# A change to a kernel

A Trainium2 kernel in Tile. Each change is traced through the code before it is run; then its result is given, and at the end why.

## The inputs

From the reference program:

~~~python
kernel_name = 'mk_xattn_ffn_d1_seqx_r4_750c02'
~~~

The reference program's inputs, by name, type and shape:

~~~text
x: float32 [16, 128, 512]
ctx_2048: float32 [16, 128, 512]
L0_xattn_w_in: float32 [384, 128]
L0_xattn_b_in: float32 [384]
L0_xattn_w_out: float32 [128, 128]
L0_xattn_b_out: float32 [128]
L0_xattn_w_ct: float32 [128, 128]
L0_xattn_b_ct: float32 [128]
L0_ffn_Wr: float32 [16, 512]
L0_ffn_bias: float32 [16]
L0_ffn_Wg: float32 [16, 512, 256]
L0_ffn_Wu: float32 [16, 512, 256]
L0_ffn_Wd: float32 [16, 256, 512]
L0_ffn_sWg: float32 [512, 256]
L0_ffn_sWu: float32 [512, 256]
L0_ffn_sWd: float32 [256, 512]
~~~

## The kernel

This version passes the check below.

~~~python
import heapq
import itertools
from contextlib import ExitStack
import concourse.bass as bass
import concourse.tile as tile
from concourse import mybir
from concourse.masks import make_identity
from concourse._compat import with_exitstack
F32 = mybir.dt.float32
F32R = mybir.dt.float32r
BF16 = mybir.dt.bfloat16
I32 = mybir.dt.int32
AF = mybir.ActivationFunctionType
ALU = mybir.AluOpType
AX = mybir.AxisListType
PSUM = bass.MemoryType.PSUM
P = 128
BAND = 64
HEADS = 8
TOPK = 2
MASK = -1e30
LN_EPS = 1e-5
W_EPS = 1e-9
CAPACITY = (512, 448, 416, 384, 352, 320, 320, 288, 272, 256, 256, 256, 224, 208, 192, 160)
@with_exitstack
def xattn_moe_kernel(
    ctx: ExitStack,
    tc: tile.TileContext,
    x: bass.AP,
    enc: bass.AP,
    w_inT: bass.AP,
    b_in: bass.AP,
    w_outT: bass.AP,
    b_out: bass.AP,
    w_ct: bass.AP,
    b_ct: bass.AP,
    wrT: bass.AP,
    r_bias: bass.AP,
    Wg: bass.AP,
    Wu: bass.AP,
    Wd: bass.AP,
    sWg: bass.AP,
    sWu: bass.AP,
    sWd: bass.AP,
    out: bass.AP,
):
    nc = tc.nc
    V = nc.vector
    N, E, T = x.shape
    assert E == P and T == 4 * P
    D = E // HEADS
    B = BAND
    NB = T // B
    NP = HEADS // 2
    SCALE = 1.0 / D**0.5
    NX, H, I = Wg.shape
    HC, IC = H // P, I // P
    GR = 4
    NG = N // GR
    ROWS = N * P
    WX = H + 4
    CAPS = CAPACITY
    NT = [-(-c // P) for c in CAPS]
    NTM = max(NT)
    FAR = float(1 << 20)
    parts = [(0, 0), (0, 1), (0, 2), (1, 0), (1, 1), (2, 0)]
    NS = len(parts) * D
    const = ctx.enter_context(tc.tile_pool(name="const", bufs=1))
    f2 = ctx.enter_context(tc.tile_pool(name="f2", bufs=2))
    yp = ctx.enter_context(tc.tile_pool(name="yp", bufs=3))
    fp = ctx.enter_context(tc.tile_pool(name="fp", bufs=1))
    raws = ctx.enter_context(tc.tile_pool(name="raw", bufs=4))
    wa = ctx.enter_context(tc.tile_pool(name="wa", bufs=1))
    early = ctx.enter_context(ExitStack())
    sk = early.enter_context(tc.tile_pool(name="sk", bufs=1))
    ap = early.enter_context(tc.tile_pool(name="ap", bufs=4))
    xp = early.enter_context(tc.tile_pool(name="xp", bufs=5))
    dr = ctx.enter_context(tc.tile_pool(name="dr", bufs=1, space=bass.MemoryType.DRAM))
    dr2 = ctx.enter_context(tc.tile_pool(name="dr2", bufs=2, space=bass.MemoryType.DRAM))
    xrows = dr.tile([ROWS, WX], F32, tag="xrows", name="xrows")
    def f32(t):
        return t.bitcast(F32)
    acc = {}
    def load_x(n):
        acc[n] = xp.tile([P, T], F32, tag="x", name=f"x{n}")
        nc.sync.dma_start(acc[n], x[n])
    wi = const.tile([P, 3 * E], F32, tag="wi", name="wi")
    wo = const.tile([P, E], F32, tag="wo", name="wo")
    wc = const.tile([P, E], F32, tag="wc", name="wc")
    wr = const.tile([P, HC, NX], F32, tag="wr", name="wr")
    bin_ = const.tile([P, 3], F32, tag="bin", name="bin")
    bo = const.tile([P, 1], F32, tag="bo", name="bo")
    bc = const.tile([P, 1], F32, tag="bc", name="bc")
    rb = const.tile([P, NX], F32, tag="rb", name="rb")
    load_x(0)
    nc.scalar.dma_start(wi, w_inT)
    nc.scalar.dma_start(bin_, b_in.rearrange("(k p) -> p k", p=P))
    nc.scalar.dma_start(wo, w_outT)
    nc.scalar.dma_start(wc, w_ct)
    nc.scalar.dma_start(bo, b_out.rearrange("(p k) -> p k", k=1))
    nc.scalar.dma_start(bc, b_ct.rearrange("(p k) -> p k", k=1))
    nc.scalar.dma_start(wr, wrT.rearrange("(c p) e -> p c e", p=P))
    nc.scalar.dma_start(rb, r_bias.partition_broadcast(P))
    ident = const.tile([P, P], F32, tag="ident", name="ident")
    make_identity(nc, ident)
    identb = const.tile([P, P], BF16, tag="identb", name="identb")
    V.tensor_copy(identb, ident)
    keep = const.tile([P, 2, B], F32, tag="keep", name="keep")
    nc.gpsimd.memset(keep, 1.0)
    for g in range(2):
        rows = slice(B * g, B * (g + 1))
        nc.gpsimd.affine_select(
            out=keep[rows, 0, :], in_=keep[rows, 0, :], compare_op=ALU.is_ge, fill=0.0,
            base=0, pattern=[[1, B]], channel_multiplier=-1,
        )
        nc.gpsimd.affine_select(
            out=keep[rows, 1, :], in_=keep[rows, 1, :], compare_op=ALU.is_ge, fill=0.0,
            base=0, pattern=[[-1, B]], channel_multiplier=1,
        )
    hide = const.tile([P, 2, B], BF16, tag="hide", name="hide")
    V.tensor_scalar(hide, keep, -1.0, -MASK, ALU.add, ALU.mult)
    onesb = const.tile([P, 2 * D], F32, tag="onesb", name="onesb")
    V.memset(onesb, 0.0)
    for g in range(2):
        V.memset(onesb[B * g : B * (g + 1), D * g : D * (g + 1)], 1.0)
    rank = const.tile([P, NX], F32, tag="rank", name="rank")
    iota = const.tile([P, NX], F32, tag="iota", name="iota")
    for k in range(NX):
        nc.gpsimd.memset(rank[:, k : k + 1], float(NX - k))
        nc.gpsimd.memset(iota[:, k : k + 1], float(k))
    mhalf = const.tile([P, N], F32, tag="mhalf", name="mhalf")
    nc.gpsimd.memset(mhalf, -0.5)
    upper = const.tile([P, P], BF16, tag="upper", name="upper")
    nc.gpsimd.memset(upper, 1.0)
    nc.gpsimd.affine_select(
        out=upper, in_=upper, compare_op=ALU.is_gt, fill=0.0,
        base=0, pattern=[[1, P]], channel_multiplier=-1,
    )
    ones = const.tile([P, P], BF16, tag="ones", name="ones")
    nc.gpsimd.memset(ones, 1.0)
    numi = const.tile([P, P], I32, tag="numi", name="numi")
    nc.gpsimd.iota(numi, pattern=[[1, P]], base=0, channel_multiplier=0)
    nums = const.tile([P, P], F32, tag="nums", name="nums")
    V.tensor_copy(nums, numi)
    pidi = const.tile([P, 1], I32, tag="pidi", name="pidi")
    nc.gpsimd.iota(pidi, pattern=[[0, 1]], base=0, channel_multiplier=1)
    pid = const.tile([P, 1], F32, tag="pid", name="pid")
    V.tensor_copy(pid, pidi)
    tok = const.tile([P, N], F32, tag="tok", name="tok")
    tile1 = const.tile([P, TOPK, N], F32, tag="tile1", name="tile1")
    jp = const.tile([P, NTM], F32, tag="jp", name="jp")
    for n in range(N):
        V.tensor_scalar(tok[:, n : n + 1], pid, float(P * n), None, ALU.add)
        nc.gpsimd.memset(tile1[:, :, n : n + 1], float(n + 1))
    for j in range(NTM):
        V.tensor_scalar(jp[:, j : j + 1], pid, float(P * j), None, ALU.add)
    trash = const.tile([P, NTM], F32, tag="trash", name="trash")
    V.tensor_scalar(trash, jp, float(ROWS), None, ALU.add)
    stack = const.tile([2 * NX, NX], F32, tag="stack", name="stack")
    make_identity(nc, stack[0:NX, :])
    nc.sync.dma_start(stack[NX : 2 * NX, :], stack[0:NX, :])
    wr2 = const.tile([P, HC, 2 * NX], F32R, tag="wr2", name="wr2")
    cnt = const.tile([P, NX], F32, tag="cnt", name="cnt")
    hot0 = const.tile([P, NX], F32, tag="hot0", name="hot0")
    e0 = const.tile([P, 1], F32, tag="e0", name="e0")
    e0i = const.tile([P, 1], I32, tag="e0i", name="e0i")
    mv1 = const.tile([P, N, 2], F32, tag="mv1", name="mv1")
    mv2 = const.tile([P, N, 2], F32, tag="mv2", name="mv2")
    rs1 = const.tile([P, N], F32, tag="rs1", name="rs1")
    rs2 = const.tile([P, N], F32, tag="rs2", name="rs2")
    def stats(src, mv, rs, n):
        s6 = f2.tile([P, 6], F32, tag="st", name="st")
        V.bn_stats(s6, src)
        V.bn_aggr(mv[:, n, :], s6)
        yield 0.7
        one = slice(n, n + 1)
        nc.gpsimd.tensor_scalar(rs[:, one], mv[:, n, 1:2], LN_EPS, None, ALU.add)
        nc.gpsimd.tensor_tensor(rs[:, one], rs[:, one], mhalf[:, 0:1], ALU.pow)
    def normalise(dst, src, mv, rs, n):
        V.tensor_scalar(dst, src, mv[:, n, 0:1], rs[:, n : n + 1], ALU.subtract, ALU.mult)
    pool = {}
    WN = HC * I
    def load(k, *mats):
        raw = [raws.tile([P, WN], F32, tag="raw", name=f"raw{k}_{j}") for j in range(3)]
        for t, w in zip(raw, mats):
            nc.sync.dma_start(t.rearrange("p (c i) -> p c i", i=w.shape[-1]), w)
        return raw
    def load_dyn(k, ap):
        v = nc.values_load(
            ap, engines=(mybir.EngineType.SP,), min_val=0, max_val=NX - 1,
            skip_runtime_bounds_check_because="the number of an expert: a sum over a one-hot row",
        )
        return load(
            k, Wg[bass.ds(v, 1)].rearrange("o (c p) i -> p (o c) i", p=P),
            Wu[bass.ds(v, 1)].rearrange("o (c p) i -> p (o c) i", p=P),
            Wd[bass.ds(v, 1)].rearrange("o (c p) h -> p (o c) h", p=P),
        )
    def split_w(pool, k, raw, engines):
        hi = pool.tile([P, 3 * WN], F32R, tag="whi", name=f"whi{k}")
        lo = pool.tile([P, 3 * WN], F32R, tag="wlo", name=f"wlo{k}")
        for j in range(3):
            s = slice(WN * j, WN * (j + 1))
            nc.scalar.copy(hi[:, s], raw[j])
            engines[j].tensor_tensor(lo[:, s], raw[j], f32(hi[:, s]), ALU.subtract)
        return hi, lo
    def views(w):
        return (
            w[:, 0:WN].rearrange("p (c i) -> p c i", c=HC),
            w[:, WN : 2 * WN].rearrange("p (c i) -> p c i", c=HC),
            w[:, 2 * WN :].rearrange("p (c h) -> p c h", c=IC),
        )
    def turn(px, hi, lo, src, m, cols):
        for c in range(HC):
            nc.tensor.transpose(px[:, c, 0:m], src[0:m, P * c : P * (c + 1)], ident[0:m, 0:m])
        yield 0.7
        nc.scalar.copy(hi[:, :, cols], px[:, :, 0:m])
        yield 0.7
        V.tensor_tensor(lo[:, :, cols], px[:, :, 0:m], f32(hi[:, :, cols]), ALU.subtract)
    live = {}
    def weave(*processes):
        queue = [(at, i, p) for i, (at, p) in enumerate(processes)]
        heapq.heapify(queue)
        serial = itertools.count(len(queue))
        while queue:
            at, i, p = heapq.heappop(queue)
            for wait in p:
                if isinstance(wait, (int, float)):
                    heapq.heappush(queue, (at + wait, i, p))
                    break
                heapq.heappush(queue, (at, next(serial), wait))
    def up(name, bank, w, x, n, h, after=None):
        whi, wlo = views(w[0]), views(w[1])
        xhi, xlo = x
        hhi, hlo = h
        for i in range(IC):
            ic = slice(P * i, P * (i + 1))
            ps = []
            for j in range(2):
                ps.append(bank(f"gu{name}_{i}_{j}")[:, 0:n])
                steps = [(a, b, c) for c in range(HC) for a, b in ((whi, xhi), (whi, xlo), (wlo, xhi))]
                for s, (a, b, c) in enumerate(steps):
                    nc.tensor.matmul(
                        ps[j], a[j][:, c, ic], b[:, c, 0:n], start=(s == 0), stop=(s == len(steps) - 1)
                    )
                    if s % 4 == 3:
                        yield 0.9
                if j == 0:
                    ht = pool["x"].tile([P, T], F32, tag="h", name=f"h{name}_{i}")[:, 0:n]
                    silu = nc.scalar.activation(ht, ps[0], AF.Silu)
                    if after is not None:
                        with tc.issue_after(silu.ins):
                            after()
            V.tensor_tensor(ht, ht, ps[1], ALU.mult)
            yield 0.7
            nc.scalar.copy(hhi[:, i, 0:n], ht)
            yield 0.7
            V.tensor_tensor(hlo[:, i, 0:n], ht, f32(hhi[:, i, 0:n]), ALU.subtract)
    def new_h(name):
        return (
            pool["x"].tile([P, IC, T], F32R, tag="hhi", name=f"hhi{name}"),
            pool["x"].tile([P, IC, T], F32R, tag="hlo", name=f"hlo{name}"),
        )
    def down(py, w, h, lo, m):
        whi, wlo = views(w[0])[2], views(w[1])[2]
        hhi, hlo = h
        steps = [(a, b, i) for i in range(IC) for a, b in ((hhi, whi), (hhi, wlo), (hlo, whi))]
        for s, (a, b, i) in enumerate(steps):
            nc.tensor.matmul(
                py[0:m, :], a[:, i, lo : lo + m], b[:, i, :],
                start=(s == 0), stop=(s == len(steps) - 1),
            )
    def clear():
        zero = yp.tile([P, H], F32, tag="y", name="zero")
        nc.gpsimd.memset(zero, 0.0)
        for j in range(NTM):
            nc.sync.dma_start(out[ROWS + P * j : ROWS + P * (j + 1), :], zero)
        yield 1.0
    hot = fp.tile([P, TOPK, N, NX], F32, tag="hot", name="hot")
    place = fp.tile([P, 2, TOPK, N], F32, tag="place", name="place")
    sel = fp.tile([P, N, NX], BF16, tag="sel", name="sel")
    run = fp.tile([P, N + 1, NX], BF16, tag="run", name="run")
    tag4 = fp.tile([P, N, 4], F32, tag="tag4", name="tag4")
    table = fp.tile([P, 2, NX * NTM], F32, tag="table", name="table")
    V.memset(run[:, 0, :], 0.0)
    def over(t, shape, axis):
        if len(t.shape) == 2 and axis == 1:
            t = t.rearrange("p (o e) -> p o e", o=1)
        elif len(t.shape) == 2:
            t = t.rearrange("p (n o) -> p n o", o=1)
        return t.to_broadcast(shape)
    def route(b, bank, xhi, xlo):
        g0 = slice(GR * b, GR * (b + 1))
        S3 = [P, GR, NX]
        pl = bank(f"pl{b}")
        for c in range(HC):
            nc.tensor.matmul(pl[0 : 2 * NX], wr2[:, c, :], xhi[:, c, :], start=(c == 0), stop=False)
            nc.tensor.matmul(
                pl[0 : 2 * NX], wr2[:, c, :], xlo[:, c, :], start=False, stop=(c == HC - 1)
            )
        yield 2.0
        lt = pool["x"].tile([2 * NX, GR * P], F32, tag="lt", name=f"lt{b}")
        nc.scalar.copy(lt, pl[0 : 2 * NX])
        yield 1.0
        pt = bank(f"pt{b}")[:, 0 : GR * NX].rearrange("p (n e) -> p n e", n=GR)
        for i in range(GR):
            nc.tensor.matmul(pt[:, i, :], lt[:, P * i : P * (i + 1)], stack, start=True, stop=True)
        yield 1.0
        def wide(name, dt=F32):
            return f2.tile(S3, dt, tag=name, name=f"{name}{b}")
        def thin(name, dt=F32):
            return f2.tile([P, GR], dt, tag=name, name=f"{name}{b}")
        lg, pb, key, tmp = wide("lg"), wide("pb"), thin("key"), wide("tmp")
        val = [thin("val0"), thin("val1")]
        tot = thin("tot")
        rankb = over(rank, S3, 1)
        V.tensor_tensor(lg, pt, over(rb, S3, 1), ALU.add)
        V.tensor_reduce(tot, lg, AX.X, ALU.max)
        V.tensor_tensor(lg, lg, over(tot, S3, 2), ALU.subtract)
        yield 0.5
        nc.scalar.activation(pb, lg, AF.Exp)
        yield 0.8
        V.tensor_reduce(tot, pb, AX.X, ALU.add)
        V.reciprocal(tot, tot)
        V.tensor_tensor(pb, pb, over(tot, S3, 2), ALU.mult)
        for k in range(TOPK):
            yield 0.4
            V.tensor_reduce(val[k], pb, AX.X, ALU.max)
            V.tensor_tensor(tmp, pb, over(val[k], S3, 2), ALU.is_equal)
            V.tensor_tensor(tmp, tmp, rankb, ALU.mult)
            yield 0.4
            V.tensor_reduce(key, tmp, AX.X, ALU.max)
            V.tensor_tensor(hot[:, k, g0, :], rankb, over(key, S3, 2), ALU.is_equal)
            if k == 0:
                V.tensor_scalar(tag4[:, g0, 1], key, -1.0, float(NX), ALU.mult, ALU.add)
                V.scalar_tensor_tensor(pb, hot[:, 0, g0, :], -2.0, pb, ALU.mult, ALU.add)
        yield 0.4
        V.tensor_tensor(tot, val[0], val[1], ALU.add)
        V.tensor_scalar(tot, tot, W_EPS, None, ALU.add)
        V.reciprocal(tot, tot)
        for k in range(TOPK):
            V.tensor_tensor(tag4[:, g0, 2 + k], val[k], tot, ALU.mult)
        V.tensor_copy(tag4[:, g0, 0], tok[:, g0])
        nc.sync.dma_start(
            xrows[P * GR * b : P * GR * (b + 1), H:].rearrange("(n p) w -> p n w", p=P),
            tag4[:, g0, :],
        )
        yield 0.4
        V.tensor_tensor(sel[:, g0, :], hot[:, 0, g0, :], hot[:, 1, g0, :], ALU.add)
        for n in range(GR * b, GR * (b + 1)):
            nc.gpsimd.tensor_tensor(run[:, n + 1, :], run[:, n, :], sel[:, n, :], ALU.add)
        yield 2.0
        pp = bank(f"pp{b}")[:, 0 : GR * NX].rearrange("p (n e) -> p n e", n=GR)
        nc.tensor.matmul(pp, upper, sel[:, g0, :], start=True, stop=False)
        nc.tensor.matmul(pp, ones, run[:, g0, :], start=False, stop=True)
        yield 0.6
        pos = f2.tile([P, TOPK, GR], F32, tag="pos", name=f"pos{b}")
        posi = f2.tile([P, TOPK, GR], I32, tag="posi", name=f"posi{b}")
        pari = f2.tile([P, 2, TOPK, GR], I32, tag="pari", name=f"pari{b}")
        for k in range(TOPK):
            V.tensor_tensor(tmp, hot[:, k, g0, :], pp, ALU.mult)
            V.tensor_reduce(pos[:, k, :], tmp, AX.X, ALU.add)
        yield 0.4
        V.tensor_copy(posi, pos)
        V.tensor_scalar(pari[:, 0], posi, 7, None, ALU.logical_shift_right)
        V.tensor_scalar(pari[:, 1], posi, P - 1, None, ALU.bitwise_and)
        for j in range(2):
            V.tensor_copy(place[:, j, :, g0], pari[:, j])
        row1 = pool["x"].tile([P, TOPK, GR, P], BF16, tag="row1", name=f"row1_{b}")
        til1 = f2.tile([P, TOPK, GR, NTM], F32, tag="til1", name=f"til1_{b}")
        both = pool["x"].tile([P, TOPK, GR, 2, NX * NTM], BF16, tag="both", name=f"both{b}")
        one = pool["x"].tile([P, GR, NX, NTM], F32, tag="one", name=f"one{b}")
        for k in range(TOPK):
            yield 0.6
            V.tensor_tensor(
                row1[:, k], over(nums, [P, GR, P], 1), over(place[:, 1, k, g0], [P, GR, P], 2),
                ALU.is_equal,
            )
            V.tensor_tensor(
                til1[:, k], over(iota[:, 0:NTM], [P, GR, NTM], 1),
                over(place[:, 0, k, g0], [P, GR, NTM], 2), ALU.is_equal,
            )
            yield 0.6
            V.tensor_tensor(
                one,
                hot[:, k, g0, :].rearrange("p n (e o) -> p n e o", o=1).to_broadcast([P, GR, NX, NTM]),
                til1[:, k].rearrange("p n (o j) -> p n o j", o=1).to_broadcast([P, GR, NX, NTM]),
                ALU.mult,
            )
            yield 0.6
            flat = one.rearrange("p n e j -> p n (e j)")
            V.tensor_tensor(
                both[:, k, :, 0, :], flat, over(tile1[:, k, g0], [P, GR, NX * NTM], 2), ALU.mult
            )
            V.tensor_scalar(both[:, k, :, 1, :], flat, pid, None, ALU.mult)
        yield 1.5
        ptab = bank(f"tab{b}")[:, 0 : 2 * NX * NTM]
        for s in range(TOPK * GR):
            nc.tensor.matmul(
                ptab, row1.rearrange("p k n r -> p (k n) r")[:, s, :],
                both.rearrange("p k n t c -> p (k n) (t c)")[:, s, :],
                start=(s == 0), stop=(s == TOPK * GR - 1),
            )
        yield 1.2
        flat = table.rearrange("p t c -> p (t c)")
        if b == 0:
            V.tensor_copy(flat, ptab)
        else:
            V.tensor_tensor(flat, ptab, flat, ALU.add)
    pool["x"] = early.enter_context(tc.tile_pool(name="ax", bufs=1))
    a1 = early.enter_context(tc.tile_pool(name="a1", bufs=1))
    a2 = early.enter_context(tc.tile_pool(name="a2", bufs=2))
    ps_s = early.enter_context(tc.tile_pool(name="ps_s", bufs=4, space=PSUM))
    ps_o = early.enter_context(tc.tile_pool(name="ps_o", bufs=1, space=PSUM))
    ps_m = early.enter_context(tc.tile_pool(name="ps_m", bufs=2, space=PSUM))
    def exp_ln():
        nc.scalar.preload_act_table_set("natural_log_exp_and_others")
    LATE = 3
    xts = {
        (b, i): dr.tile([P, HC * GR * P], F32, tag=f"xt{-b}_{i}", name=f"xt{-b}_{i}")
        for b in range(-LATE, 0) for i in range(2)
    }
    exp_ln()
    NST = 3
    qst, kst = {}, {}
    for i in (1, 2, 0):
        qst[i] = sk.tile([P, HEADS, T], BF16, tag=f"q{i}", name=f"qst{i}")
        kst[i] = sk.tile([P, HEADS, T], BF16, tag=f"k{i}", name=f"kst{i}")
    vbs = [sk.tile([P, NB, NP, 2 * D], F32, tag=f"v{i}", name=f"vb{i}") for i in range(2)]
    for t in kst.values():
        for i in range(2):
            nc.sync.dma_start(
                t[NS + i : NS + i + 1].rearrange("o h (a c) -> o (h a) c", c=P),
                ones[0 : HEADS * T // P, :],
            )
    for t in vbs:
        for g in range(2):
            nc.gpsimd.memset(t[B * g : B * (g + 1), :, :, D * (1 - g) : D * (2 - g)], 0.0)
    def bank(name):
        return ps_m.tile([P, T], F32, tag="m", name=name)
    V.tensor_copy(wr2[:, :, 0:NX], wr)
    V.tensor_tensor(wr2[:, :, NX:], wr, f32(wr2[:, :, 0:NX]), ALU.subtract)
    bo2 = const.tile([P, 1], F32, tag="bo2", name="bo2")
    won = const.tile([P, E], F32, tag="won", name="won")
    V.tensor_scalar(won, wo, -1.0, None, ALU.mult)
    pb = bank("pb")[:, 0:1]
    nc.tensor.matmul(pb, wo, bin_[:, 2:3], start=True, stop=True)
    V.tensor_tensor(bo2, pb, bo, ALU.add)
    def fetch_x(n):
        load_x(n)
        yield 1.0
    def split_shared():
        raw = load(
            "s", sWg.rearrange("(c p) i -> p c i", p=P), sWu.rearrange("(c p) i -> p c i", p=P),
            sWd.rearrange("(c p) h -> p c h", p=P),
        )
        yield 10.0
        live["sw"] = split_w(wa, "s", raw, (nc.gpsimd,) * 3)
    def project(n):
        xn = a2.tile([P, T], F32, tag="xn", name=f"xn{n}")
        live["xn", n] = xn
        yield from stats(acc[n], mv1, rs1, n)
        yield 1.2 * SLACK
        normalise(xn, acc[n], mv1, rs1, n)
        yield 1.0 * SLACK
        for which in range(2):
            ps = bank(f"p{which}{n}")
            nc.tensor.matmul(ps, wi[:, E * which : E * (which + 1)], xn, start=True, stop=True)
            yield 1.0 * SLACK
            b3 = a1.tile([P, 3, T], BF16, tag=f"b{which}", name=f"b{which}_{n}")
            r = a1.tile([P, T], F32, tag="r", name=f"r{which}_{n}")
            bias = bin_[:, which : which + 1]
            nc.scalar.activation(b3[:, 0], ps, AF.Identity, bias=bias)
            yield 0.8 * SLACK
            V.scalar_tensor_tensor(r, ps, bias, b3[:, 0], ALU.add, ALU.subtract)
            yield 0.9 * SLACK
            nc.scalar.copy(b3[:, 1], r)
            yield 0.8 * SLACK
            V.tensor_tensor(b3[:, 2], r, b3[:, 1], ALU.subtract)
            sp = dr2.tile([3, D, HEADS * T], BF16, tag=f"sp{which}", name=f"sp{which}_{n}")
            nc.sync.dma_start(sp.rearrange("r d (h t) -> (d h) r t", h=HEADS), b3)
            dst = (qst, kst)[which][n % NST].rearrange("p h t -> p (h t)")
            for r, m in ((0, 3), (3, 2), (5, 1)):
                if which == 0:
                    src = sp[(0, 3, 5).index(r)]
                    src = src.rearrange("(o d) f -> o d f", o=1).to_broadcast([m, D, HEADS * T])
                else:
                    src = sp[0:m].rearrange("r d f -> (r d) f")
                nc.sync.dma_start(dst[D * r : D * (r + m)], src)
    def values(n):
        xn = live.pop(("xn", n))
        pv = bank(f"pv{n}").rearrange("p (b c) -> p b c", b=NB)
        wv = wi[:, 2 * E :].rearrange("p (j g d) -> p g j d", g=2, d=D)
        for b in range(NB):
            for g in range(2):
                nc.tensor.matmul(
                    pv[B * g : B * (g + 1), b, :], xn[:, B * b : B * (b + 1)], wv[:, g],
                    start=True, stop=True,
                )
        yield 1.5
        vb = vbs[n % 2]
        for g in range(2):
            rows = slice(B * g, B * (g + 1))
            nc.scalar.copy(
                vb[rows, :, :, D * g : D * (g + 1)],
                pv[rows].rearrange("p b (j d) -> p b j d", d=D),
            )
            yield 0.6
    def window(b):
        return (B if b == 0 else 0), (2 * B if b == NB - 1 else 3 * B)
    def maxima(n):
        mx = a2.tile([P, NP, NB], F32, tag="mx", name=f"mx{n}")
        q, k = qst[n % NST], kst[n % NST]
        for b in range(NB):
            lo, hi = window(b)
            k0 = B * (b - 1)
            for u in range(2):
                ps = ps_s.tile([P, 2, 3 * B], F32, tag="s", name=f"s{n}_{b}_{u}")
                for i in range(2):
                    for g in range(2):
                        h = NP * g + 2 * u + i
                        nc.tensor.matmul(
                            ps[B * g : B * (g + 1), i, lo:hi], q[0:NS, h, B * b : B * (b + 1)],
                            k[0:NS, h, k0 + lo : k0 + hi], start=(i == 0), stop=False,
                            skip_group_check=True,
                        )
                for s in range(2):
                    if (s == 0 and b == 0) or (s == 1 and b == NB - 1):
                        continue
                    nc.tensor.matmul(
                        ps[:, :, 2 * B * s : 2 * B * s + B], identb,
                        hide[:, s : s + 1, :].to_broadcast([P, 2, B]), start=False, stop=True,
                        skip_group_check=True,
                    )
                V.tensor_reduce(mx[:, 2 * u : 2 * u + 2, b], ps[:, :, lo:hi], AX.X, ALU.max)
                yield PACE_M
        yield 0.6
        pm = bank(f"pm{n}")[0 : NB * NP, 0:P]
        nc.tensor.transpose(pm, mx.rearrange("p j b -> p (j b)"), ident)
        yield 0.5
        mb = a2.tile([NB * NP, 2, P], BF16, tag="mb", name=f"mb{n}")
        V.tensor_scalar(mb[:, 0], pm, -1.0, None, ALU.mult)
        V.scalar_tensor_tensor(mb[:, 1], pm, -1.0, mb[:, 0], ALU.mult, ALU.subtract)
        for i in range(2):
            for g in range(2):
                nc.sync.dma_start(
                    q[NS + i : NS + i + 1, NP * g : NP * (g + 1), :].rearrange(
                        "o j (b q) -> o (j b) q", q=B
                    ),
                    mb[:, i, B * g : B * (g + 1)],
                )
    def weigh(n):
        q, k = qst[n % NST], kst[n % NST]
        for b in range(NB):
            lo, hi = window(b)
            q0 = B * (b - 1)
            pt = ap.tile([P, NP, 3 * B], F32, tag="pt", name=f"pt{n}_{b}")
            live["pt", n, b] = pt
            for u in range(2):
                ps = ps_s.tile([P, 2, 3 * B], F32, tag="s", name=f"t{n}_{b}_{u}")
                for i in range(2):
                    for g in range(2):
                        h = NP * g + 2 * u + i
                        nc.tensor.matmul(
                            ps[B * g : B * (g + 1), i, lo:hi],
                            k[0 : NS + 2, h, B * b : B * (b + 1)],
                            q[0 : NS + 2, h, q0 + lo : q0 + hi], start=True, stop=True,
                        )
                nc.scalar.activation(
                    pt[:, 2 * u : 2 * u + 2, lo:hi], ps[:, :, lo:hi], AF.Exp, scale=SCALE
                )
                yield PACE / (2 * NB) if u == 0 else 0
            for s in range(2):
                if (s == 0 and b == 0) or (s == 1 and b == NB - 1):
                    continue
                side = pt[:, :, 2 * B * s : 2 * B * s + B]
                nc.gpsimd.tensor_tensor(
                    side, side, keep[:, s : s + 1, :].to_broadcast([P, NP, B]), ALU.mult
                )
            yield PACE / (2 * NB)
    def attend(n):
        o = ps_o.tile([P, T], F32, tag="o", name=f"o{n}")
        z = ps_o.tile([P, T], F32, tag="z", name=f"z{n}")
        vb = vbs[n % 2]
        for b in range(NB):
            lo, hi = window(b)
            q0 = B * (b - 1)
            pt = live.pop(("pt", n, b))
            for ps, w in ((o, vb[:, b]), (z, None)):
                for j in range(NP):
                    nc.tensor.matmul(
                        ps[2 * D * j : 2 * D * (j + 1), q0 + lo : q0 + hi],
                        onesb if w is None else w[:, j, :], pt[:, j, lo:hi],
                        start=(b == 0), stop=(b == NB - 1), skip_group_check=True,
                    )
                yield PACE / (2 * NB)
        yield 0.8 * SLACK
        rec = a2.tile([P, T], F32, tag="rec", name=f"rec{n}")
        nc.scalar.activation(rec, z, AF.Ln)
        yield 0.6 * SLACK
        nc.scalar.activation(rec, rec, AF.Exp, scale=-1.0)
        ec = a1.tile([P, T], F32, tag="ec", name=f"ec{n}")
        nc.sync.dma_start(ec, enc[n])
        yield 1.0 * SLACK
        y = a2.tile([P, T], F32, tag="yg", name=f"yg{n}")
        V.tensor_tensor(y, z, rec, ALU.mult)
        yield 0.7 * SLACK
        V.tensor_tensor(rec, o, rec, ALU.mult)
        yield 0.7 * SLACK
        V.scalar_tensor_tensor(rec, y, -2.0, rec, ALU.add, ALU.mult)
        yield 1.2 * SLACK
        pz = bank(f"pz{n}")
        nc.tensor.matmul(pz, won, rec, start=True, stop=True)
        yield 1.2 * SLACK
        nc.scalar.activation(y, pz, AF.Relu, bias=bo2)
        yield 0.9 * SLACK
        V.tensor_tensor(y, y, ec, ALU.mult)
        yield 1.2 * SLACK
        pc = bank(f"pc{n}")
        nc.tensor.matmul(pc, wc, y, start=True, stop=True)
        yield 1.2 * SLACK
        V.scalar_tensor_tensor(acc[n], pc, bc, acc[n], ALU.add, ALU.add)
        yield 0.7 * SLACK
        yield from stats(acc[n], mv2, rs2, n)
        yield 1.5 * SLACK
        i, b = n % GR, n // GR
        if i == 0:
            live["xt", b] = (
                pool["x"].tile([P, HC, GR * P], F32R, tag="xhi", name=f"xhi{b}"),
                pool["x"].tile([P, HC, GR * P], F32R, tag="xlo", name=f"xlo{b}"),
            )
        xr = a1.tile([P, H], F32, tag="xr", name=f"xr{n}")
        normalise(xr, acc[n], mv2, rs2, n)
        nc.sync.dma_start(xrows[P * n : P * (n + 1), 0:H], xr)
        nc.sync.dma_start(out[P * n : P * (n + 1), :], acc[n])
        yield 0.8 * SLACK
        px = bank(f"px{n}").rearrange("p (c m) -> p c m", c=HC)
        yield from turn(px, *live["xt", b], xr, P, slice(P * i, P * (i + 1)))
        if i == GR - 1:
            yield 1.0
            yield routes(b)
            if b < NG - LATE:
                yield 4.0
                yield shared(b)
            else:
                for i in range(2):
                    nc.sync.dma_start(xts[b - NG, i], f32(live["xt", b][i]).rearrange("p c t -> p (c t)"))
    def routes(b):
        yield from route(b, bank, *live["xt", b])
        if b == NG - 2:
            pf = bank("pf")[:, 0:NX]
            nc.tensor.matmul(pf, ones, run[:, N - GR, :], start=True, stop=True)
            yield 1.0
            f1, f2_ = (f2.tile([P, NX], F32, tag=t, name=t) for t in ("f1", "f2"))
            V.scalar_tensor_tensor(f1, pf, float(NX), rank, ALU.mult, ALU.add)
            V.tensor_reduce(e0, f1, AX.X, ALU.max)
            V.tensor_scalar(hot0, f1, e0, None, ALU.is_equal)
            V.tensor_tensor(f2_, hot0, iota, ALU.mult)
            V.tensor_reduce(e0, f2_, AX.X, ALU.add)
            V.tensor_copy(e0i, e0)
            yield 2.0
            live["raw0"] = load_dyn(0, e0i[0:1, :])
    def add_shared(n, py):
        ys = yp.tile([P, H], F32, tag="y", name=f"ysb{n}")
        nc.scalar.copy(ys, py)
        nc.gpsimd.dma_start(out[P * n : P * (n + 1), :], ys, accum_op=ALU.add)
    def shared(b):
        h = new_h(f"s{b}")
        yield from up(f"s{b}", bank, live["sw"], live.pop(("xt", b)), GR * P, h, exp_ln)
        yield 1.0
        for m in range(GR):
            n = GR * b + m
            py = bank(f"ys{n}")
            down(py, live["sw"], h, P * m, P)
            yield 1.5
            add_shared(n, py)
    SLACK = 2.0
    PERIOD, PACE, PACE_M = 22.0, 20.0, 0.8
    todo = [(PERIOD, split_shared()), (1.5 * PERIOD, clear())]
    for n in range(N):
        if n:
            todo.append(((n - 2) * PERIOD - 15.0, fetch_x(n)))
        todo.append(((n - 2) * PERIOD, project(n)))
        todo.append(((n - 1) * PERIOD + 9.0, values(n)))
        todo.append(((n - 1) * PERIOD + 1.0, maxima(n)))
        todo.append((n * PERIOD, weigh(n)))
        todo.append((n * PERIOD + 5.0, attend(n)))
    weave(*todo)
    pc = bank("pc")[:, 0:NX]
    nc.tensor.matmul(pc, ones, run[:, N - GR, :], start=True, stop=False)
    for n in range(N - GR, N):
        nc.tensor.matmul(pc, ones, sel[:, n, :], start=False, stop=(n == N - 1))
    V.tensor_copy(cnt, pc)
    early.close()
    reuse = dict(reuse_waits="tile")
    pool["x"] = ctx.enter_context(tc.tile_pool(name="ex", bufs=2, **reuse))
    xg = ctx.enter_context(tc.tile_pool(name="xg", bufs=1, **reuse))
    wb = ctx.enter_context(tc.tile_pool(name="wb", bufs=1, **reuse))
    ep = ctx.enter_context(tc.tile_pool(name="ep", bufs=1, **reuse))
    ps = {}
    def banks(stack, **bufs):
        for tag, n in bufs.items():
            ps[tag] = stack.enter_context(tc.tile_pool(name=f"ps_{tag}{n}", bufs=n, space=PSUM, **reuse))
    first = ctx.enter_context(ExitStack())
    banks(first, x=1, g=3, y=2)
    def bank_g(name):
        return ps["g"].tile([P, T], F32, tag="g", name=name)
    def bank_x(name):
        return ps["x"].tile([P, HC, P], F32, tag="x", name=name)
    def bank_y(name):
        return ps["y"].tile([P, H], F32, tag="y", name=name)
    SQ = [P, NX, NX]
    def ew(name, dt=F32, shape=None):
        return ep.tile(shape or [P, NX], dt, tag=name, name=name)
    ckey, before, order, crank = (ew(k) for k in ("ckey", "before", "order", "crank"))
    orderi = ew("orderi", I32)
    big, hotr = ew("big", shape=SQ), ew("hotr", shape=SQ)
    V.scalar_tensor_tensor(ckey, cnt, float(NX), rank, ALU.mult, ALU.add)
    V.scalar_tensor_tensor(ckey, hot0, FAR, ckey, ALU.mult, ALU.add)
    V.tensor_tensor(big, over(ckey, SQ, 1), over(ckey, SQ, 2), ALU.is_gt)
    V.tensor_reduce(before, big, AX.X, ALU.add)
    V.tensor_tensor(big, over(before, SQ, 1), over(iota, SQ, 2), ALU.is_equal)
    V.tensor_tensor(hotr, big, over(iota, SQ, 1), ALU.mult)
    V.tensor_reduce(order, hotr, AX.X, ALU.add)
    V.tensor_copy(orderi, order)
    S3 = [P, NX, NTM]
    ids, tab = ew("ids", shape=[P, NTM, NX]), ew("tab", shape=S3)
    pick = ew("pick", shape=[P, NX, NTM, NX])
    vm, tr, gi = ew("vm", shape=S3), ew("tr", shape=S3), ew("gi", I32, S3)
    V.scalar_tensor_tensor(
        ids.rearrange("p j e -> p e j"), table[:, 0].rearrange("p (e j) -> p e j", j=NTM), float(P),
        table[:, 1].rearrange("p (e j) -> p e j", j=NTM), ALU.mult, ALU.add,
    )
    def listed(lo, hi):
        n = hi - lo
        r, s3 = slice(lo, hi), [P, n, NTM]
        V.tensor_reduce(tab[:, r], pick[:, r], AX.X, ALU.add)
        V.tensor_tensor(vm[:, r], over(jp, s3, 1), over(crank[:, r], s3, 2), ALU.is_lt)
        V.tensor_scalar(tab[:, r], tab[:, r], -float(P) - FAR, None, ALU.add)
        V.tensor_tensor(tab[:, r], tab[:, r], vm[:, r], ALU.mult)
        V.tensor_scalar(gi[:, r], tab[:, r], FAR, None, ALU.add)
        V.tensor_scalar(tr[:, r], vm[:, r], -1.0, 1.0, ALU.mult, ALU.add)
        V.tensor_tensor(tr[:, r], tr[:, r], over(trash, s3, 1), ALU.mult)
    V.tensor_tensor(hotr[:, 0, :], hot0, cnt, ALU.mult)
    V.tensor_reduce(crank[:, 0:1], hotr[:, 0, :], AX.X, ALU.add)
    V.tensor_tensor(pick[:, 0], ids, over(hot0, [P, NTM, NX], 1), ALU.mult)
    listed(0, 1)
    NBUF = 3
    xgs = [xg.tile([P, NTM, WX], F32, tag=f"xgs{i}", name=f"xgs{i}") for i in range(NBUF)]
    for t in xgs:
        nc.gpsimd.memset(t, 0.0)
    def fetch(dst, index):
        nc.gpsimd.indirect_dma_start(
            out=dst, out_offset=None, in_=xrows,
            in_offset=bass.IndirectOffsetOnAxis(ap=index, axis=0),
            bounds_check=ROWS - 1, oob_is_err=False,
        )
    def rest():
        V.tensor_tensor(hotr, big, over(cnt, SQ, 1), ALU.mult)
        V.tensor_reduce(crank[:, 1:], hotr[:, 1:], AX.X, ALU.add)
        for j in range(NTM):
            V.tensor_tensor(pick[:, 1:, j, :], big[:, 1:], over(ids[:, j, :], [P, NX - 1, NX], 1), ALU.mult)
        listed(1, NX)
    def tile_rows(r):
        cap = GR * P if r < 0 else CAPS[r]
        return [(j, min(P, cap - P * j)) for j in range(-(-cap // P))]
    def gather(r):
        t = xgs[r % NBUF]
        for j, m in tile_rows(r):
            fetch(t[0:m, j, :], gi[0:m, r, j : j + 1])
        return t
    def tags(name, t, nt, er, vmr, trr):
        w = f2.tile([P, NTM], F32, tag="w", name=f"w{name}")
        w2 = f2.tile([P, NTM], F32, tag="w2", name=f"w2{name}")
        ti = f2.tile([P, NTM], I32, tag="ti", name=f"ti{name}")
        s = slice(0, nt)
        V.scalar_tensor_tensor(w[:, s], t[:, s, H + 1], er, t[:, s, H + 2], ALU.is_equal, ALU.mult)
        V.scalar_tensor_tensor(w2[:, s], t[:, s, H + 1], er, t[:, s, H + 3], ALU.not_equal, ALU.mult)
        V.tensor_tensor(w[:, s], w[:, s], w2[:, s], ALU.add)
        V.tensor_tensor(w[:, s], w[:, s], vmr, ALU.mult)
        V.tensor_tensor(w2[:, s], t[:, s, H], vmr, ALU.mult)
        V.tensor_tensor(ti[:, s], w2[:, s], trr, ALU.add)
        return w, ti
    def new_x(name):
        return (
            pool["x"].tile([P, HC, T], F32R, tag="xhi", name=f"xhi{name}"),
            pool["x"].tile([P, HC, T], F32R, tag="xlo", name=f"xlo{name}"),
        )
    def turn_all(r):
        x2 = new_x(f"r{r}")
        if r < 0:
            for i in range(2):
                nc.sync.dma_start(f32(x2[i]).rearrange("p c t -> p (c t)"), xts[r, i])
            return x2
        t = gs[r]
        for j, m in tile_rows(r):
            weave((0.0, turn(bank_x(f"px{r}_{j}"), *x2, t[:, j, :], m, slice(P * j, P * j + m))))
        return x2
    def add_rows(y, index):
        return nc.gpsimd.indirect_dma_start(
            out=out, out_offset=bass.IndirectOffsetOnAxis(ap=index, axis=0),
            in_=y, in_offset=None, compute_op=ALU.add,
        )
    def finish_down(r, w, h, tg):
        for j, m in tile_rows(r):
            py = bank_y(f"y{r}_{j}")
            down(py, w, h, P * j, m)
            if r < 0:
                add_shared(GR * (NG + r) + j, py)
                continue
            wt, ti = tg
            y = yp.tile([P, H], F32, tag="y", name=f"yr{r}_{j}")
            nc.scalar.activation(y[0:m, :], py[0:m, :], AF.Copy, scale=wt[0:m, j : j + 1])
            add = add_rows(y[0:m, :], ti[0:m, j : j + 1])
            if j:
                tc.declare_no_dep(add.ins, group=f"rank{r}", reason="different rows of out")
            tc.add_to_no_dep_group(f"rank{r}", add.ins)
    SPLITTERS = (nc.vector, nc.vector, nc.gpsimd)
    ws, gs, xs2, tg = {}, {}, {}, {}
    def prep(r):
        if r < 0:
            ws[r] = live["sw"]
        else:
            gs[r] = gather(r)
            ws[r] = load_dyn(r, orderi[0:1, r : r + 1]) if r else live["raw0"]
            if r == 0:
                rest()
    def split(r):
        if r >= 0:
            ws[r] = split_w((wb, wa)[r % 2], r, ws[r], SPLITTERS)
    prep(-LATE)
    prep(1 - LATE)
    xs2[-LATE] = turn_all(-LATE)
    prev = None
    for r in range(-LATE, NX):
        if r == 0:
            first.close()
            banks(ctx, x=2, g=4, y=2)
        if r + 2 < NX:
            prep(r + 2)
        if r >= 0:
            tg[r] = tags(r, gs[r], NT[r], order[:, r : r + 1], vm[:, r, 0 : NT[r]], tr[:, r, 0 : NT[r]])
        h = new_h(f"r{r}")
        weave((0.0, up(f"r{r}", bank_g, ws[r], xs2[r], GR * P if r < 0 else CAPS[r], h)))
        if r + 1 < NX:
            xs2[r + 1] = turn_all(r + 1)
        if prev is not None:
            finish_down(*prev)
        if r + 1 < NX:
            split(r + 1)
        prev = (r, ws[r], h, tg.get(r))
    finish_down(*prev)
    NJ = ROWS // P
    S = [P, NX, NJ]
    caps, tile0 = ew("caps"), ew("tile0")
    for r in range(NX):
        nc.gpsimd.memset(caps[:, r : r + 1], float(CAPS[r]))
        nc.gpsimd.memset(tile0[:, r : r + 1], float(CAPS[r] // P))
    nover, obase, otile = ew("nover"), ew("obase"), ew("otile")
    lev, lev2 = ew("lev", shape=S), ew("lev2", shape=S)
    it16 = over(iota[:, 0:NJ], S, 1)
    tile_p = ew("tile_p", shape=[P, NJ])
    V.tensor_scalar(tile_p, iota[:, 0:NJ], float(P), None, ALU.mult)
    V.tensor_tensor(lev, over(tile_p, S, 1), over(crank, S, 2), ALU.is_lt)
    V.tensor_tensor(lev2, it16, over(tile0, S, 2), ALU.is_ge)
    V.tensor_tensor(lev, lev, lev2, ALU.mult)
    V.tensor_reduce(nover, lev, AX.X, ALU.add)
    past = ew("past")
    V.tensor_tensor(past, crank, caps, ALU.is_gt)
    V.tensor_tensor(nover, nover, past, ALU.mult)
    V.tensor_tensor(hotr, over(iota, SQ, 1), over(iota, SQ, 2), ALU.is_lt)
    V.tensor_tensor(hotr, hotr, over(nover, SQ, 1), ALU.mult)
    V.tensor_reduce(obase, hotr, AX.X, ALU.add)
    V.tensor_tensor(otile, tile0, obase, ALU.subtract)
    ntot, ntoti = ew("ntot", shape=[P, 1]), ew("ntoti", I32, [P, 1])
    V.tensor_reduce(ntot, nover, AX.X, ALU.add)
    V.tensor_copy(ntoti, ntot)
    step = ew("step", shape=[P, 1])
    V.memset(step, 0.0)
    total = nc.values_load(
        ntoti[0:1, :], min_val=0, max_val=TOPK * ROWS // P + NX,
        skip_runtime_bounds_check_because="a count of tiles, whose sum the number of tokens bounds",
    )
    def dot(name, a, b):
        o = f2.tile([P, 1], F32, tag=name, name=name)
        m = f2.tile([P, NX], F32, tag=name + "m", name=name + "m")
        V.tensor_tensor(m, a, b, ALU.mult)
        V.tensor_reduce(o, m, AX.X, ALU.add)
        return o
    def col(name, dt=F32):
        return f2.tile([P, 1], dt, tag=name, name=name)
    with tc.For_i(0, total, 1):
        m1 = f2.tile([P, NX], F32, tag="m1", name="m1")
        m2 = f2.tile([P, NX], F32, tag="m2", name="m2")
        V.tensor_scalar(m1, obase, step, None, ALU.is_le)
        V.tensor_tensor(m2, obase, nover, ALU.add)
        V.tensor_scalar(m2, m2, step, None, ALU.is_gt)
        V.tensor_tensor(m1, m1, m2, ALU.mult)
        er, at = dot("er", m1, order), dot("at", m1, otile)
        cap, left = dot("cap", m1, caps), dot("left", m1, crank)
        eri, slot, vo, v2, to = col("eri", I32), col("slot"), col("vo"), col("v2"), col("to")
        V.tensor_copy(eri, er)
        V.tensor_tensor(at, at, step, ALU.add)
        V.scalar_tensor_tensor(slot, at, float(P), pid, ALU.mult, ALU.add)
        V.tensor_tensor(vo, slot, left, ALU.is_lt)
        V.tensor_tensor(v2, slot, cap, ALU.is_ge)
        V.tensor_tensor(vo, vo, v2, ALU.mult)
        V.tensor_scalar(step, step, 1.0, None, ALU.add)
        w = split_w(wb, "o", load_dyn("o", eri[0:1, :]), SPLITTERS)
        V.tensor_scalar(m2, iota, er, None, ALU.is_equal)
        po = bank_y("po")[:, 0:2]
        for k in range(TOPK):
            mine = f2.tile([P, N], F32, tag="mine", name=f"mine{k}")
            here = f2.tile([P, N], F32, tag="here", name=f"here{k}")
            V.tensor_tensor(big, hot[:, k], over(m2, SQ, 1), ALU.mult)
            V.tensor_reduce(mine, big, AX.X, ALU.add)
            V.tensor_scalar(here, place[:, 0, k, :], at, None, ALU.is_equal)
            V.tensor_tensor(mine, mine, here, ALU.mult)
            two = f2.tile([P, N, 2], BF16, tag="two", name=f"two{k}")
            V.tensor_tensor(two[:, :, 0], mine, tile1[:, k], ALU.mult)
            V.tensor_scalar(two[:, :, 1], mine, pid, None, ALU.mult)
            for g in range(NG):
                row1 = pool["x"].tile([P, GR, P], BF16, tag="row1", name=f"rowo{k}_{g}")
                V.tensor_tensor(
                    row1, over(nums, [P, GR, P], 1),
                    over(place[:, 1, k, GR * g : GR * (g + 1)], [P, GR, P], 2), ALU.is_equal,
                )
                for i in range(GR):
                    nc.tensor.matmul(
                        po, row1[:, i, :], two[:, GR * g + i, :],
                        start=(k, g, i) == (0, 0, 0), stop=(k, g, i) == (TOPK - 1, NG - 1, GR - 1),
                    )
        idt = f2.tile([P, 2], F32, tag="idt", name="idt")
        ido, go = col("ido"), col("go", I32)
        V.tensor_copy(idt, po)
        V.scalar_tensor_tensor(ido, idt[:, 0:1], float(P), idt[:, 1:2], ALU.mult, ALU.add)
        V.tensor_scalar(ido, ido, -float(P) - FAR, None, ALU.add)
        V.tensor_tensor(ido, ido, vo, ALU.mult)
        V.tensor_scalar(go, ido, FAR, None, ALU.add)
        V.tensor_scalar(to, vo, -1.0, 1.0, ALU.mult, ALU.add)
        V.tensor_tensor(to, to, trash[:, 0:1], ALU.mult)
        t = xgs[0]
        fetch(t[:, 0, :], go)
        wt, ti = tags("o", t, 1, er, vo, to)
        x2 = new_x("o")
        weave((0.0, turn(bank_x("pxo"), *x2, t[:, 0, :], P, slice(0, P))))
        h = new_h("o")
        weave((0.0, up("o", bank_g, w, x2, P, h)))
        py = bank_y("yo")
        down(py, w, h, 0, P)
        y = yp.tile([P, H], F32, tag="y", name="yo")
        nc.scalar.activation(y, py, AF.Copy, scale=wt[:, 0:1])
        add_rows(y, ti[:, 0:1])
def trash_rows():
    return P * max(*(-(-c // P) for c in CAPACITY))
def kernel(**inputs):
    import numpy as np
    import concourse.bacc as bacc
    from concourse.bass_utils import run_bass_kernel_spmd
    a = {k: np.asarray(v) for k, v in inputs.items()}
    n, e, t = a["x"].shape
    w = a["L0_xattn_w_in"].reshape(3, HEADS // 2, 2, e // HEADS, e)
    b = a["L0_xattn_b_in"].reshape(3, HEADS // 2, 2, e // HEADS)
    w_in = np.concatenate([w[:2].transpose(0, 3, 2, 1, 4).reshape(2 * e, e), w[2].reshape(e, e)])
    b_in = np.concatenate([b[:2].transpose(0, 3, 2, 1).reshape(2 * e), b[2].reshape(e)])
    laid = {
        "x": a["x"],
        "enc": a["ctx_2048"],
        "w_inT": w_in.T,
        "b_in": b_in,
        "w_outT": a["L0_xattn_w_out"].T,
        "b_out": a["L0_xattn_b_out"],
        "w_ct": a["L0_xattn_w_ct"],
        "b_ct": a["L0_xattn_b_ct"],
        "wrT": a["L0_ffn_Wr"].T,
        "r_bias": a["L0_ffn_bias"],
        "Wg": a["L0_ffn_Wg"],
        "Wu": a["L0_ffn_Wu"],
        "Wd": a["L0_ffn_Wd"],
        "sWg": a["L0_ffn_sWg"],
        "sWu": a["L0_ffn_sWu"],
        "sWd": a["L0_ffn_sWd"],
    }
    nc = bacc.Bacc("TRN2", target_bir_lowering=False, num_devices=1)
    arrays, args = {}, []
    for name, v in laid.items():
        v = np.ascontiguousarray(v)
        arrays[f"in_{name}_dram"] = v
        args.append(
            nc.dram_tensor(
                f"in_{name}_dram", v.shape, mybir.dt.from_np(v.dtype), kind="ExternalInput"
            ).ap()
        )
    args.append(nc.dram_tensor("out_0_dram", (n * e + trash_rows(), t), F32, kind="ExternalOutput").ap())
    with tile.TileContext(nc, schedule_with_timeline_sim=True) as tc:
        xattn_moe_kernel(tc, *args)
    r = run_bass_kernel_spmd(nc, [arrays], core_ids=[0])
    return r.results[0]["out_0_dram"][: n * e].reshape(n, e, t)
~~~

## The check

Each version is built for the chip and then run in the instruction-level simulator with its race detector on. The run must end, and the outputs must be finite and agree with the reference within bounds. A version can fail by a data race, a semaphore race, a deadlock, NaN or inf, wrong values, a read of memory that it has not written, or a refusal by the build. The simulator fills memory that was never written with NaN and refuses most reads of bytes that still belong to an earlier tile. Tile gives a tile its slot at its first write; tiles of one tag take their slots in the order in which the code first writes them, while other ready work may be reordered; a deadlock over slots is found when the kernel is built. The race detector takes semaphore waits and drains, with what follows from them, as order. Queue order serves between TensorE's matmuls and transposes, except in the row-tile case below; on another engine it does not order a compute instruction's write after an earlier compute instruction's read, whatever the distance. It also counts as data races, when nothing orders them, two engines on one PSUM bank and 32-partition quadrant, reads included; two matmuls from different row tiles of one tiling mode into one bank and quadrant; and two Pool instructions in which different Q7 cores both read or both write the same 16 partitions, the cores being counted from each operand's start partition. A wait on an engine's compute instruction covers its earlier compute instructions. Most reads of SBUF or PSUM bytes last written under another tensor's name are refused, padding included.

## Change 1, to the kernel above

~~~diff
--- before.py
+++ after.py
@@ -693,8 +693,8 @@
     early.close()
     reuse = dict(reuse_waits="tile")
     pool["x"] = ctx.enter_context(tc.tile_pool(name="ex", bufs=2, **reuse))
+    wb = ctx.enter_context(tc.tile_pool(name="wb", bufs=1, **reuse))
     xg = ctx.enter_context(tc.tile_pool(name="xg", bufs=1, **reuse))
-    wb = ctx.enter_context(tc.tile_pool(name="wb", bufs=1, **reuse))
     ep = ctx.enter_context(tc.tile_pool(name="ep", bufs=1, **reuse))
     ps = {}
     def banks(stack, **bufs):
@@ -735,24 +735,20 @@
         r, s3 = slice(lo, hi), [P, n, NTM]
         V.tensor_reduce(tab[:, r], pick[:, r], AX.X, ALU.add)
         V.tensor_tensor(vm[:, r], over(jp, s3, 1), over(crank[:, r], s3, 2), ALU.is_lt)
-        V.tensor_scalar(tab[:, r], tab[:, r], -float(P) - FAR, None, ALU.add)
-        V.tensor_tensor(tab[:, r], tab[:, r], vm[:, r], ALU.mult)
-        V.tensor_scalar(gi[:, r], tab[:, r], FAR, None, ALU.add)
+        V.scalar_tensor_tensor(gi[:, r], tab[:, r], -float(P), vm[:, r], ALU.add, ALU.mult)
         V.tensor_scalar(tr[:, r], vm[:, r], -1.0, 1.0, ALU.mult, ALU.add)
         V.tensor_tensor(tr[:, r], tr[:, r], over(trash, s3, 1), ALU.mult)
-    V.tensor_tensor(hotr[:, 0, :], hot0, cnt, ALU.mult)
-    V.tensor_reduce(crank[:, 0:1], hotr[:, 0, :], AX.X, ALU.add)
+    cnt0 = ew("cnt0")
+    V.tensor_tensor(cnt0, hot0, cnt, ALU.mult)
+    V.tensor_reduce(crank[:, 0:1], cnt0, AX.X, ALU.add)
     V.tensor_tensor(pick[:, 0], ids, over(hot0, [P, NTM, NX], 1), ALU.mult)
     listed(0, 1)
     NBUF = 3
     xgs = [xg.tile([P, NTM, WX], F32, tag=f"xgs{i}", name=f"xgs{i}") for i in range(NBUF)]
-    for t in xgs:
-        nc.gpsimd.memset(t, 0.0)
     def fetch(dst, index):
         nc.gpsimd.indirect_dma_start(
             out=dst, out_offset=None, in_=xrows,
             in_offset=bass.IndirectOffsetOnAxis(ap=index, axis=0),
-            bounds_check=ROWS - 1, oob_is_err=False,
         )
     def rest():
         V.tensor_tensor(hotr, big, over(cnt, SQ, 1), ALU.mult)
@@ -933,9 +929,7 @@
         ido, go = col("ido"), col("go", I32)
         V.tensor_copy(idt, po)
         V.scalar_tensor_tensor(ido, idt[:, 0:1], float(P), idt[:, 1:2], ALU.mult, ALU.add)
-        V.tensor_scalar(ido, ido, -float(P) - FAR, None, ALU.add)
-        V.tensor_tensor(ido, ido, vo, ALU.mult)
-        V.tensor_scalar(go, ido, FAR, None, ALU.add)
+        V.scalar_tensor_tensor(go, ido, -float(P), vo, ALU.add, ALU.mult)
         V.tensor_scalar(to, vo, -1.0, 1.0, ALU.mult, ALU.add)
         V.tensor_tensor(to, to, trash[:, 0:1], ALU.mult)
         t = xgs[0]
~~~

### Trace

1. The diff, hunk by hunk.
   - Hunk 1: pool `wb` is opened before `xg`. Only SBUF addresses after `ex` move; sizes are unchanged.
   - Hunk 2, in `listed`: three Vector ops on `tab`, `vm`, `gi` become one `scalar_tensor_tensor` that writes I32 `gi`.
   - Hunk 2, next: a new `ep` tile `cnt0` of [P, NX] replaces `hotr[:, 0, :]` as scratch.
   - Hunk 2, next: the three `nc.gpsimd.memset(t, 0.0)` on `xgs0..2` are removed.
   - Hunk 2, last: `fetch` loses `bounds_check=ROWS - 1, oob_is_err=False`.
   - Hunk 3: the overflow loop's `ido`/`go` arithmetic is fused in the same way.

2. Pool order. `wb` holds `whi` and `wlo`, and `xg` holds three tiles of [P, 4, 516] F32, which is 8256 bytes per partition each. The two swap places, so the sum grows only by `cnt0`, 64 bytes per partition before padding; no space sum is needed. Both pools live in `ctx` to the end, so stack order at closing is unaffected. What `xg` now overlays is memory of the closed `early` pools, or memory never used; this matters in step 6.

3. Fused index. Previously `tab` received −128 − FAR, was multiplied by `vm`, then received + FAR: valid slots gave id − 128, invalid ones FAR, which the bounds check skipped. Now the result is (tab − 128)·vm. `ids` is 128·Σ(n+1) + p for the listed token, because `tile1` holds n + 1. For token tile n = 0, p = 5: 128 + 5 − 128 = 5. For n = 15, p = 127: 2048 + 127 − 128 = 2047. For an invalid slot `tab` is 0 and `vm` 0, giving −0, index 0. All indices lie in 0..2047, so dropping the bounds check brings no out-of-range row. Values stay far below 2^24, where the Trainium skill's VectorE page puts the limit of exactness in fp32.
   Operand legality: two SBUF tensors and an immediate, all starting at partition 0, with output in SBUF as I32. The earlier `tensor_scalar` already converted F32 to I32 on output. Legal.

4. Does reading row 0 for an invalid slot spoil anything? Row 0 of `xrows` has columns 0..511 written by `attend(0)` and 512..515 by `route(0)`. The weight is `w * vmr` with `vmr` 0, and the finite row gives 0. The index is `t[:, s, H] * vmr + trr`, which is 0 + the trash row. The output goes to trash rows as a zero contribution. Values are correct. `tab` is no longer rewritten after the reduction, and nothing else reads it.

5. `cnt0`. `V.tensor_tensor(cnt0, hot0, cnt, ALU.mult)` writes all 16 columns, then `tensor_reduce` reads them under that name; Tile supplies the wait. `rest()` writes all of `hotr` before `hotr[:, 1:]` is read, so the lost write to `hotr[:, 0, :]` leaves no gap. Closed.

6. Removed memsets. Who now writes `xgs` before each read? Ahead of the overflow loop, the only writers left are `fetch(t[0:m, j, :], gi[0:m, r, j : j + 1])`, over `tile_rows(r)`, with `m = min(P, cap - P*j)`.
   - r = 0, `xgs0`, cap 512: j = 0..3, m = 128 each. Every partition is written. With index 0 in place of an out-of-range one, invalid rows are written too.
   - r = 1, `xgs1`, cap 448: j = 0, 1, 2 with m = 128; j = 3 with m = 448 − 384 = 64. `xgs1[64:128, 3, :]` is written by nothing.
   - r = 2, `xgs2`, cap 416: j = 3 with m = 32. `xgs2[32:128, 3, :]` is written by nothing.
   - r = 3, `xgs0`, cap 384: three full tiles.
   - r = 15, `xgs0`, cap 160: j = 1, m = 32, but r = 0 already filled those bytes under the same name.

7. Are the unwritten partitions read? `turn` takes `src[0:m, ...]` with the same m, so the transposes stay within the gathered part. `tags` does not: `V.scalar_tensor_tensor(w[:, s], t[:, s, H + 1], er, t[:, s, H + 2], ALU.is_equal, ALU.mult)` takes `t[:, s, ...]` over all 128 partitions, with `s = slice(0, nt)` and `nt = NT[1]` = ceil(448/128) = 4. So at r = 1 it reads `xgs1[64:128, 3, 513]` and `[64:128, 3, 514]`. The next lines read columns 515 and 512 of the same partitions.
   Could an earlier write under the name `xgs1` exist? r = 1 is the first rank with r % 3 = 1; the negative r use `xts` and never gather. The overflow loop uses `xgs[0]` only and comes later. None exists.

8. What lies in those bytes? The removed memset was the only thing that covered them. They were either never written, hence NaN, or they were last written by some tile of the closed `early` pools, such as one of `ax`, under another name. The simulator refuses the second read, and the first is a read of unwritten memory. Would the values themselves reach an output? `wt[0:m, j : j + 1]` and `ti[0:m, j : j + 1]` use only 64 partitions at j = 3, so NaN would stay in dead lanes of `w` and `ti`. The numerical result would be unharmed; the read itself is the offence.

9. Remaining places. Without the memset, the first write of `xgs` is the gather on the Pool queue, and slots with `bufs=1` and a distinct tag each have no rival tile. The waits that the memset carried, for release of the closed pools, move to the gather's own write, which Tile tracks. The gather of rank r + 3 into a reused buffer waits for the readers in `tags` and `turn`, as Tile tracks accesses. Hunk 3's `go` has `vo` in [P, 1], and `fetch(t[:, 0, :], go)` covers all 128 partitions; `tags("o", t, 1, ...)` reads j = 0 only. That loop is clean.

10. Weighing. Index arithmetic, the dropped `bounds_check` argument and `cnt0` all close. The fault that stands is the read in `tags` at r = 1 of `xgs1[64:128, 3, 512:516]`, with r = 2 after it. It depends on no schedule and no input, only on the capacities 448 and 416. The forecast is a refused read of memory unwritten under that tile's name. NaN reported instead is the lesser possibility.

Verdict before the run: it reads memory that it has not written, or goes out of bounds (chance of passing: 4 in 100).

### Result

The version read memory that it had not written, or went out of bounds.

~~~text
RuntimeError: Attempt to read data for sbuf tensor xgs1_7349 (id: 512) accessed memory that's partially uninitialized
~~~

## Trying a fix

Steps 6 to 8 found it: the refused `xgs1_7349` is `xgs1`, read by `tags` at rank 1 on partitions 64 to 127 of tile 3. A repair can write columns `H:` there, and likewise for `xgs2` on partitions 32 to 127.

~~~diff
--- before.py
+++ after.py
@@ -746,4 +746,6 @@
     NBUF = 3
     xgs = [xg.tile([P, NTM, WX], F32, tag=f"xgs{i}", name=f"xgs{i}") for i in range(NBUF)]
+    for t in xgs[1:]:
+        nc.gpsimd.memset(t[:, NTM - 1, H:], 0.0)
     def fetch(dst, index):
         nc.gpsimd.indirect_dma_start(
~~~

The two memsets give every partition of tile 3 its four tag columns before the gathers overwrite the first 64 or 32. All other bytes that `tags` or `turn` reads are gathered, and `xgs0` is filled whole at rank 0. No space is added. The remaining risk is a second fault hidden behind the refusal: the now partial first writes over memory of the closed pools, or the gather without its `bounds_check` argument. Both look ordered and in range. Chance of passing: 88 in 100.

The patched version passed the check.

The run confirms that the missing tag columns were the fault and that nothing behind it fails; the patched version was not run on a chip. The patch removes the unwritten read, but its values were dead: by the code the outputs are the same with or without the two memsets, so the patch only quiets the check. It gives up a small part of the change: two memsets of four columns in tile 3 return, and the gathers of those rows wait for them. Bounding the reads in `tags` by the gathered rows would be another place.

## Why change 1 failed

Rule, from the check's text and the message: most reads of SBUF or PSUM bytes not written under that tensor's name are refused, whether or not the value is used later.

On a chip only the checker objects, by the code (not run): `w` and `ti` are used as `wt[0:m, j : j + 1]` and `ti[0:m, j : j + 1]`, and elementwise lanes do not mix partitions. In the passing kernel the full memset protected these lines.

The trace in hindsight. Steps 6 and 7 decided it, and the tensor in the message is the one forecast. Step 8's account of dead lanes agrees with the code. The message says uninitialized and reports no NaN. The first run ended there, so it does not test in full the fused index, the dropped bounds check, `cnt0` or the pool swap; the patched version keeps all four and passed the simulator, which supports steps 2 to 5 there.

To carry over. When a clearing memset is removed because a gather now writes every valid row, compare the partition range of each later reader with the gather's range on partly filled tiles, including small bookkeeping operations that take all 128 partitions.
